# A change to a kernel

A Trainium2 kernel in raw Bass. Each change is traced through the code before it is run; then its result is given, and at the end why.

## The inputs

The reference program's inputs, by name, type and shape:

~~~text
L0_attn_hidden_states: float32 [8, 512, 128]
L0_attn_Wq: float32 [128, 128]
L0_attn_bq: float32 [128]
L0_attn_Wk: float32 [128, 128]
L0_attn_bk: float32 [128]
L0_attn_Wv: float32 [128, 128]
L0_attn_bv: float32 [128]
L0_attn_Wo: float32 [128, 128]
L0_attn_bo: float32 [128]
L0_attn_dist_emb: float32 [73, 8]
L0_ffn_Win: float32 [128, 64]
L0_ffn_bin_: float32 [64]
L0_ffn_W1: float32 [64, 16]
L0_ffn_b1: float32 [64, 16]
L0_ffn_W2: float32 [64, 16]
L0_ffn_b2: float32 [64]
L0_ffn_Wout: float32 [64, 128]
L0_ffn_bout: float32 [128]
~~~

## The kernel

This version passes the check below. Parts that the changes do not touch are left out, as marked.

~~~python
from contextlib import ExitStack
import concourse.bass as bass
from concourse import mybir
F32 = mybir.dt.float32
BF16 = mybir.dt.bfloat16
F16 = mybir.dt.float16
ALU = mybir.AluOpType
ACT = mybir.ActivationFunctionType
AX_X = mybir.AxisListType.X
B, L, H = 8, 512, 128
NH, D = 16, 8
LEFT, RIGHT = 64, 8
NPOS = LEFT + RIGHT + 1
M, INNER = 64, 16
P = 128
LT = L // P
BLK = P // D
NBLK = L // BLK
G = 8
NG = NH // G
Q4 = 4
NQ = G // Q4
LN_EPS = 1e-5
SCALE = float(D) ** -0.5
PROD = [(0, 0), (0, 1), (0, 2), (1, 0), (1, 1), (2, 0)]
KROWS = len(PROD) * D
MROW = KROWS
K_MID, K_LEFT, K_RIGHT = range(3)
LW = L - BLK - LEFT
RBEG = BLK + RIGHT
KW = LW + L + (L - RBEG)
KPOS = (LW, 0, LW + L - RBEG)
VW = 16
YOFF = P + LEFT - BLK
YLEN = YOFF + P + BLK
XOFF = YOFF + BLK - 1
XLEN = YLEN + BLK - 1
TPROD = [(0, 0), (0, 1), (1, 0)]
def tile_kind(rt, lt):
    return K_MID if rt == lt else K_RIGHT if lt < rt else K_LEFT
def mixed_blocks(rt, lt):
    out = []
    for g in range(P // BLK):
        d0 = (lt - rt) * P + g * BLK
        right = -d0 - (BLK - 1) >= RIGHT
        left = P - 1 - d0 <= -LEFT
        if not (right or left):
            out.append(g)
    return out
def build(nc, hidden, Wq, bq, Wk, bk, Wv, bv, Wo, bo, emb, Win, bin_, W1, b1, W2, b2, Wout, bout, out):
    qk_d = nc.dram_tensor("qk_parts", [3, P, B, L + KW], BF16, kind="Internal").ap()
    qd_d = nc.dram_tensor("q_blocked", [P, B, BLK, NBLK], BF16, kind="Internal").ap()
    qc_d = nc.dram_tensor("q_half_parts", [NG, B, BLK, D, G, 2, NBLK], F16, kind="Internal").ap()
    v_d = nc.dram_tensor("v_rows", [P, B, LT, NH, VW], F32, kind="Internal").ap()
    m_d = nc.dram_tensor("max_rows", [2, G, NBLK, BLK], BF16, kind="Internal").ap()
    x_t = hidden.rearrange("b (t p) f -> p b t f", p=P)
    o_t = out.rearrange("b (t p) f -> p b t f", p=P)
    with ExitStack() as whole:
        def sb(ctx, name, shape, dt):
            return ctx.enter_context(nc.sbuf_tensor(name, shape, dt))
        base = sb(whole, "base", [P, B, LT, H], F32)
        s_all = sb(whole, "s_all", [P, B, L // 2], F32)
        ident = sb(whole, "ident", [P, P], F32)
        toep = sb(whole, "toep", [P, 3, 2, YLEN], F16)
# ... lines 65 to 74 left out
def layer(nc, sb, t):
    x_t, base, s_all, ident, toep = t["x_t"], t["base"], t["s_all"], t["ident"], t["toep"]
    wo_t, wout2, mask_f, mask_h, mask_b = t["wo_t"], t["wout2"], t["mask_f"], t["mask_h"], t["mask_b"]
    with ExitStack() as ctx:
        def pb(name, shape, dt=F32):
            return ctx.enter_context(nc.psum_tensor(name, shape, dt))
        def sem(name):
            return ctx.enter_context(nc.semaphore(name))
        qst = sb(ctx, "qst", [P, G, L], BF16)
        kst = sb(ctx, "kst", [P, G, KW], BF16)
        vt = sb(ctx, "vt", [P, 2, LT, G, VW], F32)
        qc = sb(ctx, "qc", [P, 2, G, 2, NBLK], F16)
        bq = sb(ctx, "bq", [P, 2, 2, G, BLK, NBLK], F16)
        bqa = sb(ctx, "bqa", [P, 2, G, BLK, NBLK], F16)
# ... lines 89 to 124 left out
        eph = prob[0:D, 1, 2 * L:4 * L].bitcast(F16)[:, 0:6 * XLEN].rearrange("p (n a x) -> p n a x", n=3, a=2)
        ps_a = pb("ps_a", [P, 2, L])
        ps_b = pb("ps_b", [P, 2, 2 * L])
        ps_o = pb("ps_o", [P, L])
        ps_m = pb("ps_m", [P, L])
        FIRST_BANKS = (ps_m[:], ps_a[:, 0], ps_a[:, 1], ps_o[:], ps_b[:, 1, L:2 * L])
        d_q, d_k, d_b, d_m = ([sem(f"{n}{s}") for s in range(2)] for n in ("d_q", "d_k", "d_b", "d_m"))
        s_cp, d_md = sem("s_cp"), sem("d_md")
        s_ones, s_zero = sem("s_ones"), sem("s_zero")
        g_a, g_hi, g_lo = sem("g_a"), sem("g_hi"), sem("g_lo")
        g_first = sem("g_first")
        a_full, a_free = sem("a_full"), sem("a_free")
        b_full, e_done = sem("b_full"), sem("e_done")
# ... lines 138 to 144 left out
        c_w, c_cst, c_row, c_pad = sem("c_w"), sem("c_cst"), sem("c_row"), sem("c_pad")
        c_zero, c_ident = sem("c_zero"), sem("c_ident")
        c_wT, c_wTc = sem("c_wT"), sem("c_wTc")
        c_ebT, c_ep = sem("c_ebT"), sem("c_ep")
        c_col, c_vec, c_var = sem("c_col"), sem("c_vec"), sem("c_var")
        c_ln = sem("c_ln")
# ... lines 151 to 154 left out
        NW, NCST, NROW, NPAD = 5, 5, 5, 8 + BLK + 2
        NREM = 3
        KH = KW // 2
        NSQ, NST = 16 * (1 + NH), 16 * (1 + NH + 3)
        NDQ = 2
        NDB = 2 * len(PROD) + 1
        NU = NQ * LT * 2
        NP = NQ * LT
        APU = NBLK // NU
        U_A = 11
        A0 = APU * (NU - U_A)
        T3, OT, OUT, T0, MAX1, T1, T2, MAX2 = range(8)
        NMISC = 8
        def slot(s):
            return slice(64 * s, 64 * s + 64)
        def stack(s, n=KROWS + 1):
            return slice(64 * s, 64 * s + n)
        def misc(b, i, last=False):
            return NMISC * b + i - 2 - (1 if last and i >= NMISC else 0)
        def a_units(u):
            if u < U_A:
                return [(1, A0 + APU * u + i) for i in range(APU)]
            return [(2, APU * (u - U_A) + i) for i in range(APU)]
        def has(n_ahead, hg, last):
            return not last or hg + n_ahead < NG
        def batches(eng, body):
            body(0, True, False, True)
            with eng.Fori(1, B - 2) as b:
                body(b, False, False, True)
            body(B - 2, False, False, False)
            body(B - 1, False, True, False)
        with nc.Block() as block:
            @block.sync
            def _(sp):
                def load_q(b, hg):
                    sp.dma_start(qc[:, hg].rearrange("p h a g -> p (h a g)"),
                                 t["qc_d"][hg, b].rearrange("j d h a g -> (j d) (h a g)")).then_inc(d_q[hg], 16)
                    sp.dma_start(qx[slot(hg)], t["qd_d"][hg * G * D:(hg + 1) * G * D, b].rearrange("p j g -> p (j g)")).then_inc(d_q[hg], 16)
                def load_k(b, hg):
                    sp.dma_start(ka[slot(hg)], t["qk_d"][0, hg * G * D:(hg + 1) * G * D, b, L:]).then_inc(d_k[hg], 16)
                def load_b(b, hg):
                    hd = slice(hg * G * D, (hg + 1) * G * D)
                    for n, (pq, pk) in enumerate(PROD):
                        r = slice(64 * hg + n * D, 64 * hg + (n + 1) * D)
                        for dst, src in ((qst[r], t["qk_d"][pq, hd, b, 0:L]), (kst[r], t["qk_d"][pk, hd, b, L:])):
                            sp.dma_start(dst, src.rearrange("(h d) l -> d h l", h=G)).then_inc(d_b[hg], 16)
                def load_v(b, hg):
                    sp.dma_start(vt[:, hg], t["v_d"][:, b, :, hg * G:(hg + 1) * G]).then_inc(d_b[hg], 16)
                def max_row(n, s, i):
                    sp.wait_ge(m_free, i + 2)
                    sp.dma_start(t["m_d"][s].rearrange("h g j -> g h j"), mrow[:, s].rearrange("g (h j) -> g h j", h=G)).then_inc(d_md, 16)
                    sp.wait_ge(d_md, 16 * (n + 1))
                    r = 64 * s + MROW
                    sp.dma_start(qst[r:r + 1], t["m_d"][s].rearrange("h g j -> (h g j)").rearrange("(a h l) -> a h l", a=1, h=G)).then_inc(d_m[s], 16)
                def store(b, i):
                    sp.wait_ge(m_free, i + 2)
                    sp.dma_start(t["o_t"][:, b], base[:, b]).then_inc(s_done, 16)
                def store_q(p):
                    sp.wait_ge(c_ql, p + 1)
                    sp.dma_start(t["qd_d"][:, p], qd[:]).then_inc(c_out, 16)
                    for h in range(NH):
                        sp.dma_start(t["qc_d"][h // G, p, :, :, h % G].rearrange("j d a g -> d j (a g)"),
                                     qh[h * D:(h + 1) * D].rearrange("d j a g -> d j (a g)")).then_inc(c_out, 16)
                def store_v(p):
                    sp.wait_ge(v_free, p + 1)
                    sp.dma_start(t["v_d"][:, p], vrow[:]).then_inc(c_out, 16)
                def store_first(p):
                    sp.wait_ge(c_hi, 2 * p + 2)
                    sp.dma_start(t["qk_d"][0, :, p], parts[:, 0]).then_inc(c_out, 16)
                def store_rest(p):
                    sp.wait_ge(c_lo, NREM * p + NREM)
                    sp.dma_start(t["qk_d"][1:3, :, p].rearrange("a p l -> p a l"), parts[:, 1:3]).then_inc(c_out, 16)
# ... lines 227 to 254 left out
                def on_rows(v, n):
                    return bass.AP(v.tensor, v.offset, [[0, n], [1, H]])
# ... lines 257 to 269 left out
                for h in range(2):
                    half = slice(M * h, M * h + M)
                    sp.dma_start(colb[half, 4:5], t["bin_"].rearrange("(p a) -> p a", a=1)).then_inc(c_row, 16)
                sp.dma_start(base[:, 2:B], x_t[:, 2:B]).then_inc(c_x[1], 16)
                for h in range(2):
                    half = slice(M * h, M * h + M)
                    sp.dma_start(t["b2c"][half], t["b2"].rearrange("(p a) -> p a", a=1)).then_inc(c_pad, 16)
                    sp.dma_start(t["w1c"][half], t["W1"]).then_inc(c_pad, 16)
                    sp.dma_start(t["b1c"][half], t["b1"]).then_inc(c_pad, 16)
                    sp.dma_start(t["w2c"][half], t["W2"]).then_inc(c_pad, 16)
                sp.wait_ge(c_zero, 3)
                for h in range(2):
                    sp.dma_start(wout2[M * h:M * h + M, h], t["Wout"]).then_inc(c_pad, 16)
                sp.wait_ge(c_ep, 3)
                for j in range(BLK):
                    sp.dma_start(toep[j * D:(j + 1) * D], eph[:, :, :, BLK - 1 - j:BLK - 1 - j + YLEN]).then_inc(c_pad, 16)
                store_q(0)
                store_first(0)
                sp.wait_ge(c_out, NSQ + 16)
# ... lines 289 to 291 left out
                load_k(0, 1)
                store_v(0)
                store_rest(0)
                sp.wait_ge(c_out, NST)
                sp.wait_ge(s_ones, 2)
                load_v(0, 0)
                load_b(0, 0)
                store_q(1)
# ... lines 300 to 307 left out
            def _(pool):
                def diagonal(s):
                    return nc.gpsimd.tensor_tensor(bd[slot(s)], qx[slot(s)].unsqueeze(1).broadcast_to([G * D, G, L]),
                                                   mask_b[slot(s), 0:G].unsqueeze(2).broadcast_to([G * D, G, L]), ALU.mult)
                def spread(out, s, part):
                    return nc.gpsimd.tensor_tensor(out, qc[:, s, :, part].unsqueeze(2).broadcast_to([P, G, BLK, NBLK]),
                                                   mask_h[:].unsqueeze(1).unsqueeze(3).broadcast_to([P, G, BLK, NBLK]), ALU.mult)
                def biases(p):
                    pool.wait_ge(c_ln, p + 1)
                    nc.gpsimd.tensor_tensor(base[:, p], base[:, p], rows[:, 3:4].broadcast_to([P, LT, H]), ALU.add).then_inc(c_base, 1)
                def lowest(p):
                    for i, c in enumerate((slice(0, L), slice(L, L + KH), slice(L + KH, L + KW))):
                        pool.wait_ge(c_mid, NREM * p + i + 1)
                        nc.gpsimd.tensor_tensor(parts[:, 2, c], rem[:, c], parts[:, 1, c], ALU.subtract).then_inc(c_lo, 1)
# ... lines 322 to 348 left out
                nc.gpsimd.affine_select(out=mask_f[:], in_=mask_f[:], compare_op=ALU.is_ge, fill=0.0, base=0,
                                        pattern=[[-D, BLK]], channel_multiplier=1).then_inc(c_ident, 1)
                pool.wait_ge(c_ident, 2)
                nc.gpsimd.affine_select(out=mask_f[:], in_=mask_f[:], compare_op=ALU.is_ge, fill=0.0, base=D - 1,
                                        pattern=[[D, BLK]], channel_multiplier=-1).then_inc(c_ident, 1)
                pool.wait_ge(c_ident, 3)
                nc.gpsimd.tensor_copy(mask_h[:], mask_f[:]).then_inc(c_ident, 1)
                for s in range(2):
                    pool.wait_ge(c_ident, 4 + s)
                    nc.gpsimd.tensor_copy(mask_b[slot(s), 0:G], mask_f[slot(s), G * s:G * s + G]).then_inc(c_ident, 1)
                pool.wait_ge(c_ident, 6)
                for s in range(2):
                    nc.gpsimd.memset(kst[64 * s + 32:64 * s + KROWS + 1], 1.0).then_inc(s_ones, 1)
                    pool.wait_ge(s_ones, s + 1)
                lowest(0)
                pool.wait_ge(c_ident, 6)
                pool.wait_ge(d_q[0], 16 * NDQ)
                diagonal(0).then_inc(g_a, 2)
                spread(bq[:, 0, 1], 0, 1).then_inc(g_lo, 1)
                pool.wait_ge(d_q[1], 16 * NDQ)
                pool.wait_ge(g_lo, 1)
                diagonal(1).then_inc(g_a, 1)
                pool.wait_ge(g_a, 3)
                spread(bqa[:, 1], 1, 0).then_inc(g_a, 1)
                pool.wait_ge(c_row, 16 * NROW + 1)
                lowest(1)
                biases(0)
# ... lines 376 to 378 left out
            def _(pe):
                def turn_x(p, ps):
                    pe.wait_ge(c_ln, p + 1)
                    for n in range(LT):
                        m = nc.tensor.transpose(ps[:, n * P:(n + 1) * P], xn[:, n], ident[:])
                    m.then_inc(t_full, 1)
                def project_q(p, ps):
                    pe.wait_ge(t_free, p + 1)
                    nc.tensor.matmul(ps, wT[:, 0], xT[:], start=True, stop=True).then_inc(q_full, 1)
                def project_k(p, ps):
                    nc.tensor.matmul(ps, wT[:, 1], xT[:], start=True, stop=True).then_inc(k_full, 1)
                def project_v(p, ps):
                    for n in range(LT):
                        m = nc.tensor.matmul(ps[:, n * P:(n + 1) * P], xT[:, n * P:(n + 1) * P], wT[:, 2],
                                             start=(n == 0), stop=True, skip_group_check=True)
                    m.then_inc(v_full, 1)
                def project_s(p, ps):
                    for h in range(2):
                        m = nc.tensor.matmul(ps[M * h:M * h + M, 0:L // 2], win[:], xT[:, h * (L // 2):(h + 1) * (L // 2)],
                                             start=True, stop=True)
                    m.then_inc(s_full, 1)
                def a_ready(b, hg):
                    pe.wait_ge(g_a, 2 * (2 * b + hg) + 2)
                    pe.wait_ge(d_k[hg], 16 * (b + 1))
                def a_unit(a, g, s):
                    ps = ps_a[:, g % 2]
                    c0, c1 = max(0, g * BLK - LEFT), min(L, g * BLK + BLK + RIGHT)
                    pe.wait_ge(a_free, a + 1)
                    first = True
                    for kind, lo, hi in ((K_LEFT, 0, c0), (K_MID, c0, c1), (K_RIGHT, c1, L)):
                        if hi > lo:
                            o = KPOS[kind]
                            nc.tensor.matmul(ps[:, lo:hi], bd[slot(s)].rearrange("p h (j g) -> p (h j) g", j=BLK)[:, :, g],
                                             ka[slot(s), o + lo:o + hi], start=first, stop=True, skip_group_check=True)
                            first = False
                    y = c0 - g * BLK + YOFF
                    nc.tensor.matmul(ps[:, c0:c1], bqa[:, s].rearrange("p h j g -> p (h j) g")[:, :, g],
                                     toep[:, K_MID, 0, y:y + c1 - c0], start=False, stop=True, skip_group_check=True).then_inc(a_full, 1)
                def b_unit(n, u, s):
                    hq, rt, half = u // (2 * LT), u // 2 % LT, u % 2
                    pe.wait_ge(e_done, n + 1)
                    for i in range(2):
                        lt = 2 * half + i
                        kind = tile_kind(rt, lt)
                        ps = ps_b[:, u % 2, i * L:(i + 1) * L]
                        by_head = ps.rearrange("p (g h j) -> p g h j", g=P // BLK, h=Q4)
                        k0 = KPOS[kind] + rt * P
                        for h in range(Q4):
                            m = nc.tensor.matmul(by_head[:, :, h], kst[stack(s), hq * Q4 + h, k0:k0 + P],
                                                 qst[stack(s), hq * Q4 + h, lt * P:(lt + 1) * P].rearrange("p (g j) -> p g j", j=BLK),
                                                 start=(h == 0), stop=True, skip_group_check=True)
                        for g in mixed_blocks(rt, lt):
                            blk = lt * (P // BLK) + g
                            y = rt * P - blk * BLK + YOFF
                            for pq, pe_ in TPROD:
                                q = bq[:, s, pq, hq * Q4:(hq + 1) * Q4].rearrange("p h j g -> p (h j) g")[:, :, blk]
                                m = nc.tensor.matmul(ps[:, g * Q4 * BLK:(g + 1) * Q4 * BLK], toep[:, kind, pe_, y:y + P], q,
                                                     start=False, stop=True, skip_group_check=True)
                    m.then_inc(b_full, 1)
                def values(n, q, r, s):
                    hq, rt = r // LT, r % LT
                    if rt == 0:
                        pe.wait_ge(o_free, q + 1)
                    pe.wait_ge(e_done, 2 * n + 4)
                    p = prob[:, r % 2].rearrange("p (g h j) -> p g h j", h=Q4, j=BLK)
                    for h in range(Q4):
                        m = nc.tensor.matmul(ps_o[32 * h:32 * h + VW], vt[:, s, rt, hq * Q4 + h], p[:, :, h],
                                             start=(rt == 0), stop=(rt == LT - 1), tile_position=(0, 32 * h))
                    m.then_inc(p_free, 1)
                def max_rows(i, n, s):
                    pe.wait_ge(a_free, NBLK * (n + 1) + 2)
                    pe.wait_ge(m_free, i + 1)
                    nc.tensor.transpose(ps_m[0:NBLK, 0:P], mcol[:, s], ident[:]).then_inc(m_full, 1)
                def turn_sums(i, q, s):
                    pe.wait_ge(o_free, q + 2)
                    pe.wait_ge(m_free, i + 1)
                    for lt in range(LT):
                        m = nc.tensor.transpose(ps_m[:, lt * P:(lt + 1) * P], osb[:, s, lt * P:(lt + 1) * P], ident[:])
                    m.then_inc(m_full, 1)
                def turn_output(i):
                    pe.wait_ge(m_free, i + 1)
                    for lt in range(LT):
                        m = nc.tensor.transpose(ps_m[:, lt * P:(lt + 1) * P], onorm[:, lt].rearrange("p q h d -> p (q h d)"), ident[:])
                    m.then_inc(m_full, 1)
                def output(i, b):
                    pe.wait_ge(m_free, i + 1)
                    pe.wait_ge(r_free, INNER * b + INNER + 2)
                    for lt in range(LT):
                        ps = ps_m[:, lt * P:(lt + 1) * P]
                        c = lt % 2 * P
                        nc.tensor.matmul(ps, oT[:, lt * P:(lt + 1) * P], wo_t[:], start=(lt == 0), stop=True, skip_group_check=True)
                        m = nc.tensor.matmul(ps, gT[:, c:c + P], wout2[:, lt // 2], start=False, stop=True, skip_group_check=True)
                    m.then_inc(m_full, 1)
                def body(b, first, last, prep):
                    for hg in range(NG):
                        n = 2 * b + hg
                        pe.wait_ge(d_b[hg], 16 * NDB * (b + 1))
                        pe.wait_ge(d_m[hg], 16 * (b + 1))
                        pe.wait_ge(g_hi, n + 1)
                        pe.wait_ge(g_lo, n + 1)
                        for u in range(NU):
                            if u == U_A and has(2, hg, last):
                                a_ready(b + 1, hg)
                            for ahead, g in a_units(u):
                                if has(ahead, hg, last):
                                    a_unit(NBLK * (n + ahead) + g, g, (hg + ahead) % 2)
                            b_unit(NU * n + u, u, hg)
                            r = NP * n + u // 2
                            if u % 2 == 0 and u >= 2:
                                values(r - 1, NQ * n + (u // 2 - 1) // LT, u // 2 - 1, hg)
# ... lines 489 to 511 left out
                            if u == 9:
                                if prep:
                                    pe.wait_ge(v_free if hg else t_free, b + 3)
                                turn_sums(misc(b, T2 if hg else T0), NQ * n, 0)
                            if u == U_A and has(1, hg, last):
                                max_rows(misc(b, MAX2 if hg else MAX1), n + 1, 1 - hg)
                            if u == 13 and prep:
                                pe.wait_ge(m_free, misc(b, MAX2 if hg else MAX1) + 2)
                                if hg:
                                    project_s(b + 2, ps_m[:])
# ... lines 522 to 527 left out
                w.then_inc(c_wT, 1)
                nc.tensor.transpose(ps_b[0:D, 1, 0:NPOS], emb_sb, ident[0:NPOS, 0:NPOS]).then_inc(c_ebT, 1)
                pe.wait_ge(c_wTc, 1)
                pe.wait_ge(c_cst, 16 * NCST)
# ... lines 532 to 559 left out
            def _(dve):
                cnt = [0]
                def link(ins):
                    cnt[0] += 1
                    ins.then_inc(c_vec, 1)
                    dve.wait_ge(c_vec, cnt[0])
                def statistics(b0, b1, i):
                    for b in range(b0, b1):
                        for n in range(LT):
                            m = nc.vector.bn_stats(stats[:, b, n], base[:, b, n])
                    link(m)
                    for b in range(b0, b1):
                        for n in range(LT):
                            m = nc.vector.bn_aggr(mv[:, b, n], stats[:, b, n])
                    link(m)
                    bs = slice(b0, b1)
                    nc.vector.tensor_scalar(var[:, bs], mv[:, bs, :, 1], LN_EPS, None, ALU.add).then_inc(c_var, 1)
                    dve.wait_ge(c_var, 2 * i + 2)
                    link(nc.vector.reciprocal(tmp[:, 0, bs], std[:, bs]))
                    link(nc.vector.tensor_tensor(tmp[:, 1, bs], tmp[:, 0, bs], tmp[:, 0, bs], ALU.mult))
                    link(nc.vector.tensor_tensor(tmp[:, 2, bs], tmp[:, 1, bs], var[:, bs], ALU.mult))
                    link(nc.vector.tensor_scalar(tmp[:, 1, bs], tmp[:, 2, bs], -0.5, 1.5, ALU.mult, ALU.add))
                    link(nc.vector.tensor_tensor(rstd[:, bs], tmp[:, 0, bs], tmp[:, 1, bs], ALU.mult))
                def normal(p):
                    for n in range(LT):
                        m = nc.vector.tensor_scalar(xn[:, n], base[:, p, n], mv[:, p, n, 0:1], rstd[:, p, n:n + 1],
                                                    ALU.subtract, ALU.mult)
                    m.then_inc(c_ln, 1)
                def copy_xT(p, ps):
                    dve.wait_ge(t_full, p + 1)
                    nc.vector.tensor_copy(xT[:], ps).then_inc(t_free, 1)
                def remainder(p, i):
                    c = (slice(0, L), slice(L, L + KH), slice(L + KH, L + KW))[i]
                    dve.wait_ge(c_hi, 2 * p + (2 if i else 1))
                    nc.vector.tensor_tensor(rem[:, c], qkf[:, c], parts[:, 0, c], ALU.subtract).then_inc(c_rem, 1)
                def second_half_part(p):
                    dve.wait_ge(c_hb, 2 * p + 2)
                    nc.vector.tensor_tensor(qh[:, :, 1].rearrange("p j g -> p g j"),
                                            qkf[:, 0:L].rearrange("p (g j) -> p g j", j=BLK),
                                            qh[:, :, 0].rearrange("p j g -> p g j"), ALU.subtract).then_inc(c_ql, 1)
                def mlp_inputs(p, ps):
                    dve.wait_ge(s_full, p + 1)
                    nc.vector.tensor_scalar(s_all[:, p], ps[:, 0:L // 2], colb[:, 4:5], None, ALU.add).then_inc(s_free, 1)
                def v_rows(p, ps, stored):
                    dve.wait_ge(v_full, p + 1)
                    if stored:
                        dve.wait_ge(c_out, NST * p)
                    nc.vector.tensor_tensor(vrow[:, :, :, 0:D], ps.rearrange("p (n h d) -> p n h d", n=LT, h=NH),
                                            rows[:, 0:1].broadcast_to([P, LT, H]).rearrange("p n (h d) -> p n h d", h=NH),
                                            ALU.add).then_inc(v_free, 1)
                def maximum(a, g, s):
                    dve.wait_ge(a_full, a + 1)
                    nc.vector.tensor_reduce(mcol[:, s, g:g + 1], ps_a[:, g % 2], AX_X, ALU.max, negate=True).then_inc(a_free, 1)
                def max_rows(i, s):
                    dve.wait_ge(m_full, i + 1)
                    nc.vector.tensor_copy(mrow[:, s], ps_m[0:NBLK, 0:P]).then_inc(m_free, 1)
                def sums(n, s):
                    dve.wait_ge(p_free, LT * (n + 1) + 2)
                    nc.vector.tensor_copy(osb[:, s], ps_o[:]).then_inc(o_free, 1)
                def divide(i, n, q):
                    dve.wait_ge(m_full, i + 1)
                    ps = ps_m[:].rearrange("p (t h i) -> p t h i", t=LT, h=Q4)
                    nc.vector.reciprocal(rden[:, q % 2], ps[:, :, :, D]).then_inc(s_rec, 1)
                    dve.wait_ge(s_rec, n + 1)
                    nc.vector.tensor_tensor(onorm[:, :, q], ps[:, :, :, 0:D],
                                            rden[:, q % 2].unsqueeze(3).broadcast_to([P, LT, Q4, D]), ALU.mult).then_inc(m_free, 1)
                def inputs(b):
                    dve.wait_ge(r_full, INNER * b + 1)
                    nc.vector.tensor_copy(s_cur[:], s_all[:, b]).then_inc(s_cp, 1)
                def unit_sum(b, k):
                    n = INNER * b + k
                    dve.wait_ge(r_full, n + 2)
                    if k == 0:
                        nc.vector.tensor_scalar(acc[:, 0], relu[:, 0], t["w2c"][:, 0:1], t["b2c"][:, 0:1], ALU.mult,
                                                ALU.add).then_inc(r_free, 1)
                    else:
                        dve.wait_ge(r_free, n + 2)
                        out = gT[:] if k == INNER - 1 else acc[:, k % 2]
                        nc.vector.scalar_tensor_tensor(out=out, in0=relu[:, k % 2], scalar=t["w2c"][:, k:k + 1],
                                                       in1=acc[:, 1 - k % 2], op0=ALU.mult, op1=ALU.add).then_inc(r_free, 1)
                def copy_oT(i):
                    dve.wait_ge(m_full, i + 1)
                    nc.vector.tensor_copy(oT[:], ps_m[:]).then_inc(m_free, 1)
                def result(i, b):
                    dve.wait_ge(m_full, i + 1)
                    nc.vector.tensor_tensor(base[:, b], base[:, b], ps_m[:].rearrange("p (n f) -> p n f", n=LT),
                                            ALU.add).then_inc(m_free, 1)
                def body(b, first, last, prep):
                    for hg in range(NG):
                        n = 2 * b + hg
                        before = not (first and hg == 0)
                        for u in range(NU):
                            if u == 0 and hg == 0:
                                inputs(b)
                            if u == 1 and before:
                                sums(NQ * n - 1, 1)
                            if u == 9:
                                sums(NQ * n, 0)
                            if u == U_A + 1 and has(1, hg, last):
                                max_rows(misc(b, MAX2 if hg else MAX1), 1 - hg)
                            for ahead, g in a_units(u):
                                if has(ahead, hg, last):
                                    maximum(NBLK * (n + ahead) + g, g, (hg + ahead) % 2)
                            if u == 2 and before:
                                divide(misc(b, T1 if hg else T3), NQ * n - 1, 1 if hg else 3)
                            if u == 4 and hg == 0 and not first:
                                copy_oT(misc(b, OT))
                            if u == 6 and hg == 0 and not first:
                                result(misc(b, OUT), b - 1)
                            if u == 10:
                                divide(misc(b, T2 if hg else T0), NQ * n, 2 * hg)
                            if u == 5 and has(1, hg, last):
                                if not (first and hg == 0):
                                    dve.wait_ge(b_full, NU * n)
                                dve.wait_ge(g_a, 2 * (n + 2))
                                nc.vector.tensor_copy(bq[:, 1 - hg, 0], bqa[:, 1 - hg]).then_inc(g_hi, 1)
                            if u % 2 == 1:
                                unit_sum(b, (NU * hg + u) // 2)
                            if prep and hg == 0:
                                if u == 3:
                                    normal(b + 2)
                                if u == 8:
                                    copy_xT(b + 2, ps_m[:])
                            if prep and hg == 1:
                                if u == 3:
                                    remainder(b + 2, 0)
                                if u == 4:
                                    second_half_part(b + 2)
                                if u == 8:
                                    v_rows(b + 2, ps_m[:], True)
                                if u == 11:
                                    remainder(b + 2, 1)
                                if u == 12:
                                    remainder(b + 2, 2)
                                if u == 14:
                                    mlp_inputs(b + 2, ps_m[:])
                dve.sem_inc(a_free, 2)
                dve.sem_inc(o_free, 1)
                dve.sem_inc(m_free, 1)
# ... lines 699 to 703 left out
                statistics(0, 2, 0)
                dve.wait_ge(c_wT, 1)
                nc.vector.tensor_copy(wT[:].rearrange("p n f -> p (n f)"), ps_b[:, 0, 0:3 * H]).then_inc(c_wTc, 1)
                normal(0)
                dve.wait_ge(c_cst, 16 * NCST)
                nc.vector.tensor_scalar(colc[:, 0:1], colb[:, 0:1], SCALE, None, ALU.mult).then_inc(c_col, 1)
                nc.vector.tensor_copy(colc[:, 1:2], colb[:, 1:2]).then_inc(c_col, 1)
                nc.vector.tensor_tensor(colc[:, 2:3], colb[:, 1:2], colb[:, 2:3], ALU.add).then_inc(c_col, 1)
                nc.vector.tensor_tensor(colc[:, 3:4], colb[:, 1:2], colb[:, 3:4], ALU.add).then_inc(c_col, 1)
                copy_xT(0, FIRST_BANKS[0])
                nc.vector.tensor_copy(wo_t[:], ps_b[:, 0, 3 * H:4 * H]).then_inc(c_wTc, 1)
                band0 = XOFF - LEFT
                dve.wait_ge(c_ebT, 1)
                nc.vector.tensor_copy(ep[:, 0, band0:band0 + NPOS], ps_b[0:D, 1, 0:NPOS]).then_inc(c_ep, 1)
                dve.wait_ge(c_ep, 1)
                e_l, e_r = ep[:, 0, band0:band0 + 1], ep[:, 0, band0 + NPOS - 1:band0 + NPOS]
                link(nc.vector.tensor_scalar(ep[:, 0, 0:band0], ep[:, 0, 0:band0], e_l, None, ALU.add))
                link(nc.vector.tensor_scalar(ep[:, 0, band0 + NPOS:XLEN], ep[:, 0, band0 + NPOS:XLEN], e_r, None, ALU.add))
                link(nc.vector.tensor_scalar(ep[:, K_LEFT], ep[:, 0], e_l, None, ALU.subtract))
                link(nc.vector.tensor_scalar(ep[:, K_RIGHT], ep[:, 0], e_r, None, ALU.subtract))
                nc.vector.tensor_copy(eph[:, :, 0], ep).then_inc(c_ep, 1)
                dve.wait_ge(c_ep, 2)
                nc.vector.tensor_tensor(eph[:, :, 1], ep, eph[:, :, 0], ALU.subtract).then_inc(c_ep, 1)
                second_half_part(0)
                remainder(0, 0)
                remainder(0, 1)
                remainder(0, 2)
                dve.wait_ge(c_row, 16 * NROW)
                v_rows(0, FIRST_BANKS[3], False)
                normal(1)
                mlp_inputs(0, FIRST_BANKS[4])
                copy_xT(1, FIRST_BANKS[0])
                dve.wait_ge(c_x[1], 16)
# ... lines 737 to 740 left out
                nc.vector.tensor_tensor(bqa[:, 0], qc[:, 0, :, 0].unsqueeze(2).broadcast_to([P, G, BLK, NBLK]),
                                        mask_h[:].unsqueeze(1).unsqueeze(3).broadcast_to([P, G, BLK, NBLK]), ALU.mult).then_inc(g_first, 1)
                dve.wait_ge(g_first, 1)
                nc.vector.tensor_copy(bq[:, 0, 0], bqa[:, 0]).then_inc(g_hi, 1)
                second_half_part(1)
                remainder(1, 0)
# ... lines 747 to 763 left out
            def _(act):
                def q_row(p, ps, stored):
                    act.wait_ge(q_full, p + 1)
                    if stored:
                        act.wait_ge(c_out, NST * p)
                    nc.scalar.activation(qkf[:, 0:L], ps, ACT.Identity, bias=colc[:, 0:1], scale=SCALE).then_inc(q_free, 1)
                def k_row(p, ps, kind, last=False):
                    act.wait_ge(k_full, p + 1)
                    r0, r1 = {K_LEFT: (0, LW), K_MID: (0, L), K_RIGHT: (RBEG, L)}[kind]
                    o = L + KPOS[kind]
                    m = nc.scalar.activation(qkf[:, o + r0:o + r1], ps[:, r0:r1], ACT.Identity, bias=colc[:, 1 + kind:2 + kind], scale=1.0)
                    if kind == K_RIGHT:
                        m.then_inc(k_free, 1)
                def blocked_q(p):
                    act.wait_ge(q_free, p + 1)
                    blocked = qkf[:, 0:L].rearrange("p (g j) -> p j g", j=BLK)
                    nc.scalar.copy(qd[:], blocked).then_inc(c_hb, 1)
                    nc.scalar.copy(qh[:, :, 0], blocked).then_inc(c_hb, 1)
                def first_part(p, k):
                    act.wait_ge(k_free if k else q_free, p + 1)
                    c = slice(L, L + KW) if k else slice(0, L)
                    nc.scalar.copy(parts[:, 0, c], qkf[:, c]).then_inc(c_hi, 1)
                def second_part(p, i):
                    act.wait_ge(c_rem, NREM * p + i + 1)
                    c = (slice(0, L), slice(L, L + KH), slice(L + KH, L + KW))[i]
                    nc.scalar.copy(parts[:, 1, c], rem[:, c]).then_inc(c_mid, 1)
# ... lines 790 to 838 left out
                    first_part(p, 1)
                    for i in range(NREM):
                        second_part(p, i)
                batches(act, body)
_INS = ["L0_attn_hidden_states", "L0_attn_Wq", "L0_attn_bq", "L0_attn_Wk", "L0_attn_bk", "L0_attn_Wv", "L0_attn_bv",
        "L0_attn_Wo", "L0_attn_bo", "L0_attn_dist_emb", "L0_ffn_Win", "L0_ffn_bin_", "L0_ffn_W1", "L0_ffn_b1",
        "L0_ffn_W2", "L0_ffn_b2", "L0_ffn_Wout", "L0_ffn_bout"]
def kernel(**inputs):
# ... lines 847 to 852 left out
    for name in _INS:
        a = _np.ascontiguousarray(inputs[name])
        arrays[f"in_{name}_dram"] = a
        args.append(nc.dram_tensor(f"in_{name}_dram", a.shape, _mybir.dt.from_np(a.dtype), kind="ExternalInput").ap())
    args.append(nc.dram_tensor("out_0_dram", (B, L, H), _mybir.dt.from_np(_np.dtype("float32")), kind="ExternalOutput").ap())
# ... lines 858 to 861 left out
~~~

## The check

Each version is built for the chip and then run in the instruction-level simulator with its race detector on. The run must end, and the outputs must be finite and agree with the reference within bounds. A version can fail by a data race, a semaphore race, a deadlock, NaN or inf, wrong values, a read of memory that it has not written, or a refusal by the build. The simulator fills memory that was never written with NaN and refuses most reads of bytes that still belong to an earlier tile. The race detector takes semaphore waits and drains, with what follows from them, as order. Queue order serves between TensorE's matmuls and transposes, except in the row-tile case below; on another engine it does not order a compute instruction's write after an earlier compute instruction's read, whatever the distance. It also counts as data races, when nothing orders them, two engines on one PSUM bank and 32-partition quadrant, reads included; two matmuls from different row tiles of one tiling mode into one bank and quadrant; and two Pool instructions in which different Q7 cores both read or both write the same 16 partitions, the cores being counted from each operand's start partition. A wait on an engine's compute instruction covers its earlier compute instructions. Most reads of SBUF or PSUM bytes last written under another tensor's name are refused, padding included.

## Change 1, to the kernel above

~~~diff
--- before.py
+++ after.py
@@ -160,9 +160,7 @@
         NDB = 2 * len(PROD) + 1
         NU = NQ * LT * 2
         NP = NQ * LT
-        APU = NBLK // NU
-        U_A = 11
-        A0 = APU * (NU - U_A)
+        A0 = 10
         T3, OT, OUT, T0, MAX1, T1, T2, MAX2 = range(8)
         NMISC = 8
         def slot(s):
@@ -171,10 +169,43 @@
             return slice(64 * s, 64 * s + n)
         def misc(b, i, last=False):
             return NMISC * b + i - 2 - (1 if last and i >= NMISC else 0)
-        def a_units(u):
-            if u < U_A:
-                return [(1, A0 + APU * u + i) for i in range(APU)]
-            return [(2, APU * (u - U_A) + i) for i in range(APU)]
+        def spacing():
+            other = {0: {1: 1024, 3: 1024, 5: 2048, 7: 1024, 9: 1024, 13: 2048},
+                     1: {1: 1024, 3: 2048, 7: 2048, 9: 1024, 13: 1024}}
+            plan = []
+            for hg in range(NG):
+                work = []
+                for u in range(NU):
+                    rt, half = u // 2 % LT, u % 2
+                    tiles = [L + len(TPROD) * Q4 * BLK * len(mixed_blocks(rt, 2 * half + i)) for i in range(2)]
+                    work += [0, tiles[0], tiles[1]]
+                    if u < NU - 1:
+                        work.append((4 * L if u % 2 == 0 else 0) + other[hg].get(u, 0))
+                ahead = [w for i, w in enumerate(work)]
+                total, done, k = sum(ahead), 0, 0
+                places = []
+                i = 0
+                for u in range(NU):
+                    unit = []
+                    for place in range(3):
+                        done += work[i]
+                        i += 1
+                        here = []
+                        while k < NBLK and done * NBLK >= (k + 0.3) * total:
+                            here.append((1, A0 + k) if k < NBLK - A0 else (2, k - (NBLK - A0)))
+                            k += 1
+                        unit.append(here)
+                    if u < NU - 1:
+                        done += work[i]
+                        i += 1
+                    places.append(unit)
+                while k < NBLK:
+                    places[-1][-1].append((2, k - (NBLK - A0)))
+                    k += 1
+                plan.append(places)
+            return plan
+        PLAN = spacing()
+        U_LAST = [max(u for u in range(NU) if any((1, NBLK - 1) in place for place in PLAN[hg][u])) for hg in range(NG)]
         def has(n_ahead, hg, last):
             return not last or hg + n_ahead < NG
         def batches(eng, body):
@@ -280,9 +311,6 @@
                 sp.wait_ge(c_zero, 3)
                 for h in range(2):
                     sp.dma_start(wout2[M * h:M * h + M, h], t["Wout"]).then_inc(c_pad, 16)
-                sp.wait_ge(c_ep, 3)
-                for j in range(BLK):
-                    sp.dma_start(toep[j * D:(j + 1) * D], eph[:, :, :, BLK - 1 - j:BLK - 1 - j + YLEN]).then_inc(c_pad, 16)
                 store_q(0)
                 store_first(0)
                 sp.wait_ge(c_out, NSQ + 16)
@@ -292,6 +320,9 @@
                 load_k(0, 1)
                 store_v(0)
                 store_rest(0)
+                sp.wait_ge(c_ep, 3)
+                for j in range(BLK):
+                    sp.dma_start(toep[j * D:(j + 1) * D], eph[:, :, :, BLK - 1 - j:BLK - 1 - j + YLEN]).then_inc(c_pad, 16)
                 sp.wait_ge(c_out, NST)
                 sp.wait_ge(s_ones, 2)
                 load_v(0, 0)
@@ -357,9 +388,8 @@
                     pool.wait_ge(c_ident, 4 + s)
                     nc.gpsimd.tensor_copy(mask_b[slot(s), 0:G], mask_f[slot(s), G * s:G * s + G]).then_inc(c_ident, 1)
                 pool.wait_ge(c_ident, 6)
-                for s in range(2):
-                    nc.gpsimd.memset(kst[64 * s + 32:64 * s + KROWS + 1], 1.0).then_inc(s_ones, 1)
-                    pool.wait_ge(s_ones, s + 1)
+                nc.gpsimd.memset(kst[32:KROWS + 1], 1.0).then_inc(s_ones, 1)
+                pool.wait_ge(s_ones, 1)
                 lowest(0)
                 pool.wait_ge(c_ident, 6)
                 pool.wait_ge(d_q[0], 16 * NDQ)
@@ -414,10 +444,11 @@
                     y = c0 - g * BLK + YOFF
                     nc.tensor.matmul(ps[:, c0:c1], bqa[:, s].rearrange("p h j g -> p (h j) g")[:, :, g],
                                      toep[:, K_MID, 0, y:y + c1 - c0], start=False, stop=True, skip_group_check=True).then_inc(a_full, 1)
-                def b_unit(n, u, s):
+                def b_tile(n, u, s, i):
                     hq, rt, half = u // (2 * LT), u // 2 % LT, u % 2
-                    pe.wait_ge(e_done, n + 1)
-                    for i in range(2):
+                    if i == 0:
+                        pe.wait_ge(e_done, n + 1)
+                    if True:
                         lt = 2 * half + i
                         kind = tile_kind(rt, lt)
                         ps = ps_b[:, u % 2, i * L:(i + 1) * L]
@@ -434,7 +465,8 @@
                                 q = bq[:, s, pq, hq * Q4:(hq + 1) * Q4].rearrange("p h j g -> p (h j) g")[:, :, blk]
                                 m = nc.tensor.matmul(ps[:, g * Q4 * BLK:(g + 1) * Q4 * BLK], toep[:, kind, pe_, y:y + P], q,
                                                      start=False, stop=True, skip_group_check=True)
-                    m.then_inc(b_full, 1)
+                    if i == 1:
+                        m.then_inc(b_full, 1)
                 def values(n, q, r, s):
                     hq, rt = r // LT, r % LT
                     if rt == 0:
@@ -477,12 +509,14 @@
                         pe.wait_ge(g_hi, n + 1)
                         pe.wait_ge(g_lo, n + 1)
                         for u in range(NU):
-                            if u == U_A and has(2, hg, last):
-                                a_ready(b + 1, hg)
-                            for ahead, g in a_units(u):
-                                if has(ahead, hg, last):
-                                    a_unit(NBLK * (n + ahead) + g, g, (hg + ahead) % 2)
-                            b_unit(NU * n + u, u, hg)
+                            for place in range(3):
+                                for ahead, g in PLAN[hg][u][place]:
+                                    if has(ahead, hg, last):
+                                        if (ahead, g) == (2, 0):
+                                            a_ready(b + 1, hg)
+                                        a_unit(NBLK * (n + ahead) + g, g, (hg + ahead) % 2)
+                                if place < 2:
+                                    b_tile(NU * n + u, u, hg, place)
                             r = NP * n + u // 2
                             if u % 2 == 0 and u >= 2:
                                 values(r - 1, NQ * n + (u // 2 - 1) // LT, u // 2 - 1, hg)
@@ -513,7 +547,7 @@
                                 if prep:
                                     pe.wait_ge(v_free if hg else t_free, b + 3)
                                 turn_sums(misc(b, T2 if hg else T0), NQ * n, 0)
-                            if u == U_A and has(1, hg, last):
+                            if u == U_LAST[hg] + 1 and has(1, hg, last):
                                 max_rows(misc(b, MAX2 if hg else MAX1), n + 1, 1 - hg)
                             if u == 13 and prep:
                                 pe.wait_ge(m_free, misc(b, MAX2 if hg else MAX1) + 2)
@@ -580,11 +614,12 @@
                     link(nc.vector.tensor_tensor(tmp[:, 2, bs], tmp[:, 1, bs], var[:, bs], ALU.mult))
                     link(nc.vector.tensor_scalar(tmp[:, 1, bs], tmp[:, 2, bs], -0.5, 1.5, ALU.mult, ALU.add))
                     link(nc.vector.tensor_tensor(rstd[:, bs], tmp[:, 0, bs], tmp[:, 1, bs], ALU.mult))
-                def normal(p):
-                    for n in range(LT):
+                def normal(p, n0):
+                    for n in range(n0, n0 + 2):
                         m = nc.vector.tensor_scalar(xn[:, n], base[:, p, n], mv[:, p, n, 0:1], rstd[:, p, n:n + 1],
                                                     ALU.subtract, ALU.mult)
-                    m.then_inc(c_ln, 1)
+                    if n0:
+                        m.then_inc(c_ln, 1)
                 def copy_xT(p, ps):
                     dve.wait_ge(t_full, p + 1)
                     nc.vector.tensor_copy(xT[:], ps).then_inc(t_free, 1)
@@ -610,6 +645,10 @@
                 def maximum(a, g, s):
                     dve.wait_ge(a_full, a + 1)
                     nc.vector.tensor_reduce(mcol[:, s, g:g + 1], ps_a[:, g % 2], AX_X, ALU.max, negate=True).then_inc(a_free, 1)
+                def maxima(n, hg, u, place, last):
+                    for ahead, g in PLAN[hg][u][place]:
+                        if has(ahead, hg, last):
+                            maximum(NBLK * (n + ahead) + g, g, (hg + ahead) % 2)
                 def max_rows(i, s):
                     dve.wait_ge(m_full, i + 1)
                     nc.vector.tensor_copy(mrow[:, s], ps_m[0:NBLK, 0:P]).then_inc(m_free, 1)
@@ -651,48 +690,52 @@
                         for u in range(NU):
                             if u == 0 and hg == 0:
                                 inputs(b)
+                            maxima(n, hg, u, 0, last)
                             if u == 1 and before:
                                 sums(NQ * n - 1, 1)
                             if u == 9:
                                 sums(NQ * n, 0)
-                            if u == U_A + 1 and has(1, hg, last):
+                            if u == U_LAST[hg] + 2 and has(1, hg, last):
                                 max_rows(misc(b, MAX2 if hg else MAX1), 1 - hg)
-                            for ahead, g in a_units(u):
-                                if has(ahead, hg, last):
-                                    maximum(NBLK * (n + ahead) + g, g, (hg + ahead) % 2)
                             if u == 2 and before:
                                 divide(misc(b, T1 if hg else T3), NQ * n - 1, 1 if hg else 3)
                             if u == 4 and hg == 0 and not first:
                                 copy_oT(misc(b, OT))
                             if u == 6 and hg == 0 and not first:
                                 result(misc(b, OUT), b - 1)
+                            if u == 8 and prep:
+                                if hg:
+                                    v_rows(b + 2, ps_m[:], True)
+                                else:
+                                    copy_xT(b + 2, ps_m[:])
                             if u == 10:
                                 divide(misc(b, T2 if hg else T0), NQ * n, 2 * hg)
-                            if u == 5 and has(1, hg, last):
-                                if not (first and hg == 0):
-                                    dve.wait_ge(b_full, NU * n)
-                                dve.wait_ge(g_a, 2 * (n + 2))
-                                nc.vector.tensor_copy(bq[:, 1 - hg, 0], bqa[:, 1 - hg]).then_inc(g_hi, 1)
-                            if u % 2 == 1:
-                                unit_sum(b, (NU * hg + u) // 2)
-                            if prep and hg == 0:
+                            if u == 14 and hg == 1 and prep:
+                                mlp_inputs(b + 2, ps_m[:])
+                            maxima(n, hg, u, 1, last)
+                            if u in (4, 6) and has(1, hg, last):
+                                if u == 4:
+                                    if not (first and hg == 0):
+                                        dve.wait_ge(b_full, NU * n)
+                                    dve.wait_ge(g_a, 2 * (n + 2))
+                                hs = slice(0, Q4) if u == 4 else slice(Q4, G)
+                                m = nc.vector.tensor_copy(bq[:, 1 - hg, 0, hs], bqa[:, 1 - hg, hs])
+                                if u == 6:
+                                    m.then_inc(g_hi, 1)
+                            if prep and hg == 0 and u in (2, 3):
+                                normal(b + 2, 2 * (u - 2))
+                            if prep and hg == 1:
+                                if u == 2:
+                                    remainder(b + 2, 0)
                                 if u == 3:
-                                    normal(b + 2)
-                                if u == 8:
-                                    copy_xT(b + 2, ps_m[:])
-                            if prep and hg == 1:
-                                if u == 3:
-                                    remainder(b + 2, 0)
-                                if u == 4:
                                     second_half_part(b + 2)
-                                if u == 8:
-                                    v_rows(b + 2, ps_m[:], True)
                                 if u == 11:
                                     remainder(b + 2, 1)
                                 if u == 12:
                                     remainder(b + 2, 2)
-                                if u == 14:
-                                    mlp_inputs(b + 2, ps_m[:])
+                            maxima(n, hg, u, 2, last)
+                            if u % 2 == 1:
+                                unit_sum(b, (NU * hg + u) // 2)
                 dve.sem_inc(a_free, 2)
                 dve.sem_inc(o_free, 1)
                 dve.sem_inc(m_free, 1)
@@ -704,7 +747,8 @@
                 statistics(0, 2, 0)
                 dve.wait_ge(c_wT, 1)
                 nc.vector.tensor_copy(wT[:].rearrange("p n f -> p (n f)"), ps_b[:, 0, 0:3 * H]).then_inc(c_wTc, 1)
-                normal(0)
+                normal(0, 0)
+                normal(0, 2)
                 dve.wait_ge(c_cst, 16 * NCST)
                 nc.vector.tensor_scalar(colc[:, 0:1], colb[:, 0:1], SCALE, None, ALU.mult).then_inc(c_col, 1)
                 nc.vector.tensor_copy(colc[:, 1:2], colb[:, 1:2]).then_inc(c_col, 1)
@@ -730,7 +774,8 @@
                 remainder(0, 2)
                 dve.wait_ge(c_row, 16 * NROW)
                 v_rows(0, FIRST_BANKS[3], False)
-                normal(1)
+                normal(1, 0)
+                normal(1, 2)
                 mlp_inputs(0, FIRST_BANKS[4])
                 copy_xT(1, FIRST_BANKS[0])
                 dve.wait_ge(c_x[1], 16)
@@ -839,6 +884,10 @@
                     first_part(p, 1)
                     for i in range(NREM):
                         second_part(p, i)
+                    if p == 0:
+                        r = slice(64 + 32, 64 + KROWS + 1)
+                        nc.scalar.activation(kst[r].rearrange("p h k -> p (h k)"), ident[r, 0:1].broadcast_to([KROWS + 1 - 32, G * KW]),
+                                             ACT.Copy, bias=1.0, scale=0.0).then_inc(s_ones, 1)
                 batches(act, body)
 _INS = ["L0_attn_hidden_states", "L0_attn_Wq", "L0_attn_bq", "L0_attn_Wk", "L0_attn_bk", "L0_attn_Wv", "L0_attn_bv",
         "L0_attn_Wo", "L0_attn_bo", "L0_attn_dist_emb", "L0_ffn_Win", "L0_ffn_bin_", "L0_ffn_W1", "L0_ffn_b1",
~~~

### Trace

1. Hunks in order.
- Constants: `APU`, `U_A` go; `A0 = 10`; `spacing()`, `PLAN`, `U_LAST` come.
- Sync: the `toep` DMAs (`c_ep`, `c_pad`) move after `store_rest(0)`.
- Pool: one memset, `kst[32:49]`, `s_ones` +1, then `wait_ge(s_ones, 1)`.
- PE: `b_unit` becomes `b_tile`, with `a_unit`s before, between and after the two tiles (`ps_a`, `ps_b`, `a_free`, `e_done`, `b_full`); `a_ready` at pair (2, 0); `max_rows` at `U_LAST[hg] + 1`.
- DVE: `normal` split in halves (`xn`, `c_ln`); `maxima` at three places; the `bq` copy in halves (`g_hi`); `remainder`, `second_half_part`, `unit_sum`, `v_rows`, `copy_xT`, `mlp_inputs` moved; two calls per `normal` in the prologue.
- Act: when `p == 0`, an activation writes `kst[96:113]`, `s_ones` +1.

2. The plan by hand. `mixed_blocks` gives 8 for the diagonal, 4 for lt = rt+1, 1 for lt = rt-1, else 0. Tile costs are 2048, 1280, 704, 512. The unit costs for u 0 to 7 are 3328, 1024, 2752, 1792, 1216, 3328, 1024, 2752, sum 17216; two `hq` give 34432. The `values` gaps add 16384 and `other` adds 8192 or 7168. Totals are 59008 (hg 0) and 57984 (hg 1), a step of 1844 or 1812 over 32 blocks.
Pair (1, 31) is k = 21. For hg 0 its threshold is 39277; done is 38656 after tile 0 of u 10 and 40704 after tile 1, so u 10, place 2. For hg 1 the threshold is 38596, so u 10, place 1. `U_LAST` is [10, 10]. Each k is placed once in rising order, 22 ahead by one and 10 ahead by two, so `a_free` counts stay consecutive.

3. Does `max_rows` read `mcol` too early? PE emits it at u 11 and waits `a_free >= NBLK * (n + 1) + 2`-style counts, with `n + 1` passed in. DVE passes k = 21 at u 10, before its own `max_rows` at u 12. The ahead-by-two maxima write the other half of `mcol`. This holds, with the same units as the old `U_A` and `U_A + 1`.

4. Does PE and DVE order form a cycle? DVE takes place 0 of u before `sums` at u 1 and 9. PE emits the needed `values` at the end of u 0 and u 8, before place 0 of the next u. `divide`, `copy_xT` and `v_rows` keep their u. `a_unit` waits two back on `ps_a[:, g % 2]`, and `maximum` frees in the same order. For hg 1, pair (2, 0) has threshold 40408 and lands in u 10 place 2, one unit earlier than before; `a_ready` then waits on `g_a` and `d_k`. The Pool and Sync lines that feed them in the loop are left out, so no cycle can be shown there.

5. Is `ps_b` or a group disturbed by interleaving? `b_tile` writes `ps_b[:, u % 2, i * L:...]`, one bank per i, and `a_unit` writes `ps_a`. These are different banks, so `start` in one clears nothing in the other. `m.then_inc(b_full, 1)` on i = 1 covers i = 0, as the Trainium skill's page "TensorE: Matmul & The Clock Gate" states that matmuls complete in program order.

6. Are the split `bq` copies safe? At u 4 DVE waits `b_full >= NU * n`, so group n-1's reads of `bq[:, 1 - hg]` are over, and `g_a >= 2 * (n + 2)`, so `bqa` is written. The second half at u 6 sits behind the same waits, and its `g_hi` covers the first half. PE waits `g_hi >= n + 1` at the group start. Closed.

7. Moved `normal`, `remainder`, `second_half_part`. `xn` was last read by PE transposes that `t_full` covered for DVE in `copy_xT`. `c_ln` counts once per p, on `n0 = 2`. `remainder(b + 2, 0)` still waits `c_hi`, which comes after Act's `q_row` wait on `c_out`, so older `rem` readers are done. Whether Act issues `c_hi` and `c_hb` early enough for u 2 and u 3 rests on left-out lines.

8. `unit_sum` after place 2: it stays in odd u, and `r_full`/`r_free` counts do not change. Place 2 depends on `e_done` of an earlier unit, not on this sum directly. The Act loop is left out, and nothing printed shows a cycle.

9. The `toep` move: `eph` lives in `prob[0:D, 1]`, and its readers still add to `c_pad`, 16 DMAs. `store_rest(0)` waits `c_lo >= 3`, from Pool's `lowest(0)`, fed by `c_mid`, `c_rem`, `c_hi`. None of the printed links needs `c_pad`. The wait on `c_pad` is left out.

10. The new activation's operands: partitions 96 to 112, 17 of them; output 8 * 1432 = 11456 elements, under the 64K free limit in the skill's ScalarE page. Input is `ident[r, 0:1]` broadcast, finite, giving 0 * x + 1 = 1. `ident` was used by PE transposes before `q_full`, and Act comes after `q_full`, so it is written. `load_b(0, 1)` overwrites rows 64 to 111 behind Sync's `wait_ge(s_ones, 2)`, which needs both writers. Data is ordered.

11. Who can meet Pool's `wait_ge(s_ones, 1)`? Before, both increments came from Pool, and the waits 1 and 2 were each reached by its own count. Now the increments are Pool's memset (+1) and Act's activation (+1). The wait at 1 is met by either.
Is Act's increment held until Pool has passed its wait? Act's printed chain is `second_part(0, 2)`, which waits `c_rem >= 3`. DVE's `remainder(0, 2)` waits `c_hi >= 2`, from Act's `first_part(0, 1)`, which waits `k_full` from PE, from `xT`, from `ident`. The Pool signals that chain uses are early ones such as `ident`.
Pool's signals after the memset are `s_ones`, then `c_lo` in `lowest(0)`, then `g_a`, `g_lo`, then `c_lo` again in `lowest(1)` and `c_base` in `biases`. Act's printed prologue for p = 0 waits on none of them. `stored` for p = 0 would be a wait on 0 stores. So if Pool is slow on its mask instructions, Act can raise `s_ones` to 1 first and Pool's wait passes with its own memset unfinished. The later instructions of Pool do not read `kst`, but the wait has two possible sources. The start of the Act prologue is left out; a wait there on a later Pool signal could close this, and `c_lo` cannot come before `c_mid` from the very same loop.

12. Weighing. The plan, the banks and the split copies hold. The possible stalls in steps 4 and 7 rest on unseen lines. The one fault the printed lines carry is Pool's `wait_ge(s_ones, 1)`, which Act's unordered increment can satisfy in place of the memset's. It arises in the prologue, before the moved loop work. The forecast is a semaphore race.

Verdict before the run: it fails with a semaphore race (chance of passing: 20 in 100).

### Result

The version failed with a semaphore race.

~~~text
SemaphoreRace: Activation (I-7861) increments semaphore 110:s_ones from 1 to 2 and is not ordered after Pool (I-620)'s wait for it >= 1, which can be met by Pool (I-618) (incremented it to 1) and also by this update: on hardware the wait may pass after either.
~~~

## Trying a fix

Step 11 finds it: Activation I-7861 is the new `kst` activation, Pool I-618 the memset, I-620 `pool.wait_ge(s_ones, 1)`. A repair can order the activation's increment after the memset's; a wait in Act does so and keeps Pool's own wait.

~~~diff
--- before.py
+++ after.py
@@ -886,4 +886,5 @@
                         second_part(p, i)
                     if p == 0:
+                        act.wait_ge(s_ones, 1)
                         r = slice(64 + 32, 64 + KROWS + 1)
                         nc.scalar.activation(kst[r].rearrange("p h k -> p (h k)"), ident[r, 0:1].broadcast_to([KROWS + 1 - 32, G * KW]),
~~~

Only the memset can meet Act's wait, since Act's own increment comes later. That increment is then ordered after the one Pool's wait counts, which is safe. The memset needs only early `c_ident` counts, so a new cycle is unlikely, and Sync still needs 2. The remaining risk is a second fault, hidden so far, in the new plan or the moved DVE work, whose partner lines are partly left out. Chance of passing: 86 in 100.

The patched version passed the check.

The run confirms that the single new wait closes the race and hid no second fault in simulation; the patched version was not run on a chip. It cures the fault and undoes no line of the change. It gives up the overlap of Pool's memset with Activation's write to `kst`, which separate semaphores would keep. That the memset "needs only early `c_ident` counts" was partly a guess, since Pool's first lines are left out.

## Why change 1 failed

The message gives the rule: an increment that a wait did not count, yet could be met by, races with it when nothing orders the two. Such an increment is also safe when it is ordered after the increments that the wait counted.

In the kernel before the change both increments of `s_ones` were Pool's, and `pool.wait_ge(s_ones, s + 1)` after the first memset held back the second.

By the printed code, after the wait Pool runs `lowest(0)`, `diagonal` and `spread`, none of which touches `kst`, while Sync's `sp.wait_ge(s_ones, 2)` before `load_b(0, 0)` needs both increments. The wait really can pass early.

The trace in hindsight. The forecast was right, and step 11 decided it. The memset's own `s_ones` increment, the first of the signals that step 11 lists after the memset, is enough to close the race, as the patched version shows with `act.wait_ge(s_ones, 1)`. One link there is misstated: `first_part(0, 1)` waits on `k_free`, which Activation's own `k_row` raises after its wait on `k_full`; the dependence on PE stands. The recount agrees: totals 59008 and 57984, steps 1844 and 1812, k = 21 placed in u 10 for both groups, 11456 elements in the activation. Steps 4, 7, 8, 9 and 11 leaned on left-out lines. The result settles step 11's open point: the left-out start of the Activation prologue gives no such order. The patched version leaves the plan, the split copies and the moved `toep` loads as they were, and it passed, so the stalls left open in steps 4, 7, 8 and 9 do not occur in the simulated run.

To carry over. When one of several increments of a semaphore moves to another engine, list every wait below the full total and check that the moved increment is ordered after it or after the increments that it counts; otherwise add a wait that orders it so, as the patch does, or give each producer its own semaphore.
